# A change to a kernel

A Trainium2 kernel in raw Bass. Each change is traced through the code before it is run; then its result is given, and at the end why.

## The inputs

From the reference program:

~~~python
kernel_name = 'mk_dlrm_tower_d1_rec_r8_4f7285'
~~~

The reference program's inputs, by name, type and shape:

~~~text
r_dense_features: float32 [2048, 128]
ids: int32 [2048, 26]
tbl_0: float32 [1250, 128]
tbl_1: float32 [125000, 128]
tbl_2: float32 [1250, 128]
tbl_3: float32 [1000, 128]
tbl_4: float32 [1250, 128]
tbl_5: float32 [1000, 128]
tbl_6: float32 [1250, 128]
tbl_7: float32 [1250, 128]
tbl_8: float32 [1250, 128]
tbl_9: float32 [1250, 128]
tbl_10: float32 [1000, 128]
tbl_11: float32 [1250, 128]
tbl_12: float32 [1000, 128]
tbl_13: float32 [12500, 128]
tbl_14: float32 [1250, 128]
tbl_15: float32 [1000, 128]
tbl_16: float32 [1000, 128]
tbl_17: float32 [1250, 128]
tbl_18: float32 [1000, 128]
tbl_19: float32 [12500, 128]
tbl_20: float32 [12500, 128]
tbl_21: float32 [1250, 128]
tbl_22: float32 [1250, 128]
tbl_23: float32 [12500, 128]
tbl_24: float32 [12500, 128]
tbl_25: float32 [12500, 128]
W_top1: float32 [607, 512]
b_top1: float32 [512]
W_top2: float32 [512, 256]
b_top2: float32 [256]
W_top3: float32 [256, 1]
~~~

## The kernel

This version passes the check below.

~~~python
import concourse.bass as bass
from concourse import mybir
from contextlib import ExitStack
P = 128
QUAD = 32
def dlrm_tower_kernel(nc, dense, ids, tables, W1, b1, W2, b2, W3, y):
    fp32, fp32r, fp16, i32 = mybir.dt.float32, mybir.dt.float32r, mybir.dt.float16, mybir.dt.int32
    ALU = mybir.AluOpType
    ACT = mybir.ActivationFunctionType
    B, D = dense.shape
    F = len(tables)
    N = F + 1
    H1, H2 = W2.shape
    TILES = B // P
    PAIRS = TILES // 2
    PAIR_ROWS = N * (N - 1) // 2
    LANES = P // QUAD
    MQ = -(-(N - 1) // LANES)
    Z = MQ + 1
    UNITS = 4
    UG = P // LANES // UNITS
    BANK = 512
    HC1, HC2 = H1 // P, H2 // P
    LOOKUP = (13, 16, 19, 4, 11)
    GROUPS = ((0, 1, 2, 3), (5, 6, 7, 8), (20, 21, 22, 23), (9, 10, 14, 17), (12, 15, 18), (24, 25, 26))
    NG, GROUP, NL = len(GROUPS), len(GROUPS[0]), len(LOOKUP)
    assert sorted(LOOKUP + sum(GROUPS, ())) == list(range(N)) and GROUPS[0][0] == 0
    ROWS = tables[LOOKUP[0] - 1].shape[0]
    assert all(tables[n - 1].shape[0] == ROWS for n in LOOKUP)
    LC = -(-ROWS // P)
    LP = ROWS // LC
    assert LP * LC == ROWS
    JOBS = [(0, 1), (2,), (3,), (4,)]
    JOB_OF = {x: g for g, job in enumerate(JOBS) for x in job}
    SLOT = {x: job.index(x) for job in JOBS for x in job}
    assert sorted(JOB_OF) == list(range(NL))
    NJ = len(JOBS)
    SHARE = 8
    OHB = 4
    def runs(features):
        out, a = [], 0
        while a < len(features):
            e = a + 1
            step = features[e] - features[a] if e < len(features) else 1
            while e < len(features) and step > 0 and features[e] - features[e - 1] == step:
                e += 1
            out.append((a, features[a], features[e - 1] + 1, step if e > a + 1 else 1, e - a))
            a = e
        return out
    def columns(q):
        return min(MQ, N - 1 - MQ * q)
    def pair_row(n, m):
        return D + n * (2 * N - n - 1) // 2 + (m - n - 1)
    pair_runs = []
    for n in range(N - 1):
        for q in range(LANES):
            lo = max(0, n - MQ * q)
            if lo < columns(q):
                pair_runs.append((n, lo, columns(q), q))
    def uses_of(jobs):
        first = [("T", 0, k) for k in range(NG)]
        second = [("T", 1, k) for k in range(NG)]
        if not jobs:
            return first + second
        return first + [("J", 0)] + second + [("J", g) for g in range(1, NJ)]
    PRO = [("J", g) for g in range(NJ)]
    STEADY = len(uses_of(True))
    assert len(PRO) % 2 == 0 and STEADY % 2 == 0
    ctx = ExitStack()
    with ctx:
        def sb(name, shape, dt=fp32):
            return ctx.enter_context(nc.sbuf_tensor(name, shape, dt))
        def pb(name, shape):
            return ctx.enter_context(nc.psum_tensor(name, shape, fp32))
        def sem(name):
            return ctx.enter_context(nc.semaphore(name))
        ident = sb("ident", [P, P])
        ident16 = sb("ident16", [P, P], fp16)
        w_dense = sb("w_dense", [D, H1])
        w_dense2 = sb("w_dense2", [D, H1])
        w1_h = sb("w1_h", [P, Z, H1])
        w1_l = sb("w1_l", [P, Z, H1])
        w2_sb = sb("w2_sb", [P, HC1, H2])
        w3_sb = sb("w3_sb", [P, HC2])
        b1_sb = sb("b1_sb", [P, HC1])
        b2_sb = sb("b2_sb", [P, HC2])
        early = sb("early", [P, 3 * LC * D])
        stage = early[0:LP, :].rearrange("p (x c) -> p x c", x=3)
        tab_h = sb("tab_h", [LP, NL, LC, D])
        tab_l = sb("tab_l", [LP, NL, LC, D])
        row_i = sb("row_i", [LP, LC], i32)
        row = sb("row", [LP, LC])
        ids_all = sb("ids_all", [P, TILES, F], i32)
        ids16 = sb("ids16", [P, NL, TILES], fp16)
        onehot = sb("onehot", [LP, OHB, LC, 2 * P])
        stash = sb("stash", [D, NL, 2 * P])
        idx = sb("idx", [P, 2, F], i32)
        emb = sb("emb", [P, 2, NG, GROUP, D])
        featT = sb("featT", [D, 2, P, QUAD])
        z_raw = early[:, 0:Z * 2 * P].rearrange("p (z s) -> p z s", z=Z)
        z_h = sb("z_h", [P, Z, 2 * P])
        z_l = sb("z_l", [P, Z, 2 * P])
        h1 = early[:, Z * 2 * P:(Z + HC1) * 2 * P].rearrange("p (c s) -> p c s", c=HC1)
        h2 = sb("h2", [P, HC2, 2 * P])
        w_pair = featT[:, 1].rearrange("p s f -> p (s f)")[:, 0:MQ * H1].rearrange("p (m h) -> p m h", m=MQ)
        y_sb = sb("y_sb", [P, TILES])
        ps_t = pb("ps_t", [P, 2, BANK])
        ps_g = pb("ps_g", [P, 2, UG, P])
        ps_m = pb("ps_m", [P, BANK])
        ps_id = pb("ps_id", [P, 2, 2 * P])
        s_wd, s_wp, s_w2, s_ids = sem("s_wd"), sem("s_wp"), sem("s_w2"), sem("s_ids")
        s_stage = [sem(f"s_stage{x}") for x in range(3)]
        s_gather = [[sem(f"s_gather{b}_{k}") for k in range(NG)] for b in range(2)]
        s_idx = [sem(f"s_idx{b}") for b in range(2)]
        s_dense = [sem(f"s_dense{b}") for b in range(2)]
        s_open = sem("s_open")
        s_out = sem("s_out")
        s_zero, s_zero_feat, s_ident0, s_ident, s_ident16, s_row0, s_row, s_ids16, s_wsum = (
            sem(n) for n in ("s_zero", "s_zero_feat", "s_ident0", "s_ident", "s_ident16", "s_row0", "s_row",
                             "s_ids16", "s_wsum"))
        s_w1_h, s_w1_l, s_zero_z = sem("s_w1_h"), sem("s_w1_l"), sem("s_zero_z")
        s_tab_h, s_tab_l = sem("s_tab_h"), sem("s_tab_l")
        s_tr, s_gram, s_p1, s_p2, s_py = (sem(n) for n in ("s_tr", "s_gram", "s_p1", "s_p2", "s_py"))
        s_id, s_looked = sem("s_id"), sem("s_looked")
        s_use_v, s_use_a, s_dt = sem("s_use_v"), sem("s_use_a"), sem("s_dt")
        s_onehot, s_placed = sem("s_onehot"), sem("s_placed")
        s_gram_v, s_gram_a = sem("s_gram_v"), sem("s_gram_a")
        s_z_h, s_z_l = sem("s_z_h"), sem("s_z_l")
        s_h1, s_h2, s_y = sem("s_h1"), sem("s_h2"), sem("s_y")
        block = ctx.enter_context(nc.Block())
        dense_t = dense.rearrange("(p t) d -> t p d", t=TILES)
        ids_t = ids.rearrange("(p t) f -> t p f", t=TILES)
        def unit_move(b, u, j, q):
            c = columns(q)
            m0 = (N - 1) * j + MQ * q
            s0 = b * P + u * UG * LANES + j
            return (z_raw[QUAD * q:QUAD * (q + 1), 0:c, s0:s0 + LANES * (UG - 1) + 1:LANES]
                    .rearrange("p m g -> p g m"),
                    ps_g[QUAD * j:QUAD * (j + 1), u % 2, :, m0:m0 + c])
        def group_moves(bank, b, k):
            return [(featT[:, b, :, f0:end:step].rearrange("p s f -> p f s"),
                     ps_t[:, bank, a * P:(a + n) * P].rearrange("p (f s) -> p f s", s=P))
                    for a, f0, end, step, n in runs(GROUPS[k])]
        def stash_moves(b):
            return [(featT[:, b, :, f0:end:step].rearrange("p s f -> p f s"),
                     stash[:, a:a + n, b * P:(b + 1) * P])
                    for a, f0, end, step, n in runs(LOOKUP)]
        def job_move(bank, g):
            n = len(JOBS[g])
            return (stash[:, JOBS[g][0]:JOBS[g][0] + n, :].rearrange("p x s -> p (x s)"),
                    ps_t[:, bank, 0:n * 2 * P])
        def all_pairs(eng, pair):
            pair(0, True, True)
            with eng.Fori(1, PAIRS - 1) as i:
                pair(i, False, True)
            pair(PAIRS - 1, False, False)
        def place(use, i, jobs):
            p = uses_of(jobs).index(use)
            return p % 2, len(PRO) // 2 + STEADY // 2 * i + p // 2
        def transposed(i, b, k):
            return (2 * i + b) * NG + k + 1
        def looked_up(g, r):
            return NL * r + JOBS[g][-1] + 1
        def z_raw_free(eng, i, b):
            if isinstance(i, int) and i == 0:
                eng.wait_ge(s_tab_h, NL)
                eng.wait_ge(s_tab_l, NL)
            else:
                eng.wait_ge(s_z_h, 2 * i + b - 1)
                eng.wait_ge(s_z_l, 2 * i + b - 1)
        @block.sync
        def _(sp):
            def load_tile(i, b):
                sp.dma_start(idx[:, b, :], ids_t[2 * i + b]).then_inc(s_idx[b], 16)
                sp.dma_start(emb[:, b, 0, 0, :], dense_t[2 * i + b]).then_inc(s_dense[b], 16)
            def load_table(x):
                if x >= 3:
                    sp.wait_ge(s_tab_h, x - 2)
                    sp.wait_ge(s_tab_l, x - 2)
                sp.dma_start(stage[:, x % 3, :],
                             tables[LOOKUP[x] - 1].rearrange("(p c) d -> p (c d)", c=LC)).then_inc(s_stage[x % 3], 16)
            load_tile(0, 0)
            sp.dma_start(ids_all[:], ids.rearrange("(p t) f -> p t f", t=TILES)).then_inc(s_ids, 16)
            load_table(0)
            load_table(1)
            load_tile(0, 1)
            load_table(2)
            sp.dma_start(w_dense[:], W1[0:D, :]).then_inc(s_wd, 16)
            sp.dma_start(w_dense2[:], W1[D + PAIR_ROWS:D + PAIR_ROWS + D, :]).then_inc(s_wd, 16)
            sp.wait_ge(s_zero, 1)
            for z, (n, lo, hi, q) in enumerate(pair_runs):
                if z % SHARE == 0 and 3 + z // SHARE < NL:
                    load_table(3 + z // SHARE)
                r = pair_row(n, 1 + MQ * q + lo)
                part = QUAD * q + n
                sp.dma_start(w_pair[part:part + 1, lo:hi, :],
                             W1[r:r + hi - lo, :].rearrange("(a r) h -> a r h", a=1)).then_inc(s_wp, 16)
            sp.dma_start(w2_sb[:], W2.rearrange("(c p) n -> p c n", p=P)).then_inc(s_w2, 16)
            with nc.allow_non_contiguous_dma(reason="bias and last-layer vectors, 4 bytes a partition"):
                sp.dma_start(b1_sb[:], b1.rearrange("(c p) -> p c", p=P)).then_inc(s_w2, 16)
                sp.dma_start(b2_sb[:], b2.rearrange("(c p) -> p c", p=P)).then_inc(s_w2, 16)
                sp.dma_start(w3_sb[:], W3.rearrange("(c p) o -> p (c o)", p=P)).then_inc(s_w2, 16)
            def pair(i, jobs):
                for b in range(2):
                    sp.wait_ge(s_tr, transposed(i - 1, b, NG - 1))
                    load_tile(i, b)
            with sp.Fori(1, PAIRS) as i:
                pair(i, True)
            sp.wait_ge(s_y, PAIRS)
            sp.dma_start(y.rearrange("(p t) o -> p (t o)", t=TILES), y_sb[:]).then_inc(s_out, 16)
            sp.wait_ge(s_out, 16)
        @block.gpsimd
        def _(pool):
            pool.memset(ident[:], 0.0).then_inc(s_ident0, 1)
            pool.wait_ge(s_ident0, 1)
            pool.affine_select(out=ident[:], in_=ident[:], compare_op=ALU.not_equal, fill=1.0, base=0,
                               pattern=[[-1, P]], channel_multiplier=1).then_inc(s_ident, 1)
            pool.iota(row_i[:], pattern=[[1, LC]], base=0, channel_multiplier=LC).then_inc(s_row0, 1)
            pool.memset(w_pair[:], 0.0).then_inc(s_zero, 1)
            def tile(i, b):
                pool.wait_ge(s_idx[b], 16 * (i + 1))
                pool.sem_inc(s_open, 1)
                for k in range(NG):
                    for x, n in enumerate(GROUPS[k]):
                        if n:
                            pool.indirect_dma_start(
                                emb[:, b, k, x, :], None, tables[n - 1][:, :],
                                bass.IndirectOffsetOnAxis(ap=idx[:, b, n - 1:n], axis=0),
                            ).then_inc(s_gather[b][k], 16)
            for b in range(2):
                tile(0, b)
            with pool.Fori(1, PAIRS) as i:
                for b in range(2):
                    tile(i, b)
        @block.vector
        def _(dve):
            nc.vector.memset(featT[:, 0, :, N:QUAD], 0.0).then_inc(s_zero_feat, 1)
            dve.wait_ge(s_row0, 1)
            nc.vector.tensor_copy(row[:], row_i[:]).then_inc(s_row, 1)
            dve.wait_ge(s_ident, 1)
            nc.vector.tensor_copy(ident16[:], ident[:]).then_inc(s_ident16, 1)
            dve.wait_ge(s_ids, 16)
            for x, n in enumerate(LOOKUP):
                nc.vector.tensor_copy(ids16[:, x, :], ids_all[:, :, n - 1]).then_inc(s_ids16, 1)
            dve.wait_ge(s_row, 1)
            def one_hots(x, r):
                dve.wait_ge(s_id, NJ * r + JOB_OF[x] + 1)
                before = NL * r + x - OHB + 1 if x >= OHB else NL * (r - 1) + (x + OHB if x + OHB < NL else x) + 1
                if x >= OHB or not (isinstance(r, int) and r == 0):
                    dve.wait_ge(s_looked, before)
                for c in range(LC):
                    last = nc.vector.tensor_scalar(onehot[:, x % OHB, c, :].bitcast(fp32r), ps_id[0:LP, SLOT[x], :],
                                                   row[:, c:c + 1], None, ALU.is_equal)
                last.then_inc(s_onehot, 1)
            def evacuate(use, i, jobs):
                bank, _ = place(use, i, jobs)
                if bank:
                    return
                if use[0] == "J":
                    dve.wait_ge(s_looked, looked_up(use[1], i + 1))
                    dve.wait_ge(s_placed, 2 * (i + 1))
                    nc.vector.tensor_copy(*job_move(0, use[1])).then_inc(s_use_v, 1)
                    return
                _, b, k = use
                dve.wait_ge(s_tr, transposed(i, b, k))
                if k == 0:
                    z_raw_free(dve, i, b)
                    nc.vector.tensor_copy(z_raw[:, MQ, b * P:(b + 1) * P], ps_t[:, 0, 0:P]).then_inc(s_dt, 1)
                for move in group_moves(0, b, k):
                    last = nc.vector.tensor_copy(*move)
                last.then_inc(s_use_v, 1)
            def gram(i, b, units):
                t = 2 * i + b
                if units[0] == 0:
                    z_raw_free(dve, i, b)
                for u in units:
                    dve.wait_ge(s_gram, t * UNITS + u + 1)
                    for j in (0, 1):
                        for q in range(LANES):
                            last = nc.vector.tensor_copy(*unit_move(b, u, j, q))
                    last.then_inc(s_gram_v, 1)
            def split(i, b):
                cols = slice(b * P, (b + 1) * P)
                dve.wait_ge(s_z_h, 2 * i + b + 1)
                nc.vector.tensor_tensor(z_l[:, :, cols].bitcast(fp32r), z_raw[:, :, cols], z_h[:, :, cols],
                                        ALU.subtract).then_inc(s_z_l, 1)
            for g in range(NJ):
                for x in JOBS[g]:
                    one_hots(x, 0)
                for x in JOBS[g]:
                    dve.wait_ge(s_stage[x % 3], 16 * (x // 3 + 1))
                    dve.wait_ge(s_tab_h, x + 1)
                    nc.vector.tensor_tensor(tab_l[:, x].rearrange("p c d -> p (c d)").bitcast(fp32r), stage[:, x % 3, :],
                                            tab_h[:, x].rearrange("p c d -> p (c d)"), ALU.subtract).then_inc(s_tab_l, 1)
                if g % 2:
                    dve.wait_ge(s_looked, looked_up(g - 1, 0))
                    nc.vector.tensor_copy(*job_move(0, g - 1)).then_inc(s_use_v, 1)
            dve.wait_ge(s_tab_l, NL)
            for mm in range(MQ):
                for q in range(LANES):
                    if mm == columns(q):
                        nc.vector.memset(z_raw[QUAD * q:QUAD * (q + 1), mm:MQ, :], 0.0).then_inc(s_zero_z, 1)
            dve.wait_ge(s_wd, 32)
            nc.vector.tensor_tensor(w_dense[:], w_dense[:], w_dense2[:], ALU.add).then_inc(s_wsum, 1)
            def evacuate_tile(i, b, jobs, g):
                for k in range(NG):
                    evacuate(("T", b, k), i, jobs)
                    if jobs and k % 2 == 0 and k // 2 < len(JOBS[g]):
                        one_hots(JOBS[g][k // 2], i + 1)
            def pair(i, first, jobs):
                evacuate_tile(i, 0, jobs, 0)
                if first:
                    dve.wait_ge(s_wsum, 1)
                    dve.wait_ge(s_w1_h, 2)
                    nc.vector.tensor_tensor(w1_l[:, MQ, :].bitcast(fp32r), w_dense[:], w1_h[:, MQ, :], ALU.subtract)
                    nc.vector.tensor_tensor(w1_l[:, 0:MQ, :].bitcast(fp32r), w_pair, w1_h[:, 0:MQ, :],
                                            ALU.subtract).then_inc(s_w1_l, 1)
                    dve.wait_ge(s_w1_l, 1)
                    nc.vector.memset(featT[:, 1, :, N:QUAD], 0.0).then_inc(s_zero_feat, 1)
                if jobs:
                    one_hots(JOBS[1][0], i + 1)
                    evacuate(("J", 0), i, jobs)
                    for x in JOBS[1][1:]:
                        one_hots(x, i + 1)
                gram(i, 0, range(UNITS))
                evacuate_tile(i, 1, jobs, 2)
                if jobs:
                    evacuate(("J", 1), i, jobs)
                    for x in JOBS[3]:
                        one_hots(x, i + 1)
                split(i, 0)
                gram(i, 1, (0, 1))
                if jobs:
                    evacuate(("J", 2), i, jobs)
                gram(i, 1, (2, 3))
                split(i, 1)
                if jobs:
                    evacuate(("J", 3), i, jobs)
            all_pairs(dve, pair)
        @block.scalar
        def _(act):
            for x in range(NL):
                act.wait_ge(s_stage[x % 3], 16 * (x // 3 + 1))
                nc.scalar.copy(tab_h[:, x].rearrange("p c d -> p (c d)").bitcast(fp32r),
                               stage[:, x % 3, :]).then_inc(s_tab_h, 1)
                if x == JOBS[2][-1]:
                    act.wait_ge(s_looked, looked_up(1, 0))
                    nc.scalar.copy(*job_move(1, 1)).then_inc(s_use_a, 1)
            act.wait_ge(s_looked, looked_up(3, 0))
            nc.scalar.copy(*job_move(1, 3)).then_inc(s_use_a, 1)
            def evacuate(use, i, jobs):
                bank, _ = place(use, i, jobs)
                if not bank:
                    return
                if use[0] == "J":
                    act.wait_ge(s_looked, looked_up(use[1], i + 1))
                    act.wait_ge(s_placed, 2 * (i + 1))
                    nc.scalar.copy(*job_move(1, use[1])).then_inc(s_use_a, 1)
                    return
                _, b, k = use
                act.wait_ge(s_tr, transposed(i, b, k))
                if k == 0:
                    z_raw_free(act, i, b)
                    nc.scalar.copy(z_raw[:, MQ, b * P:(b + 1) * P], ps_t[:, 1, 0:P]).then_inc(s_dt, 1)
                for move in group_moves(1, b, k):
                    last = nc.scalar.copy(*move)
                last.then_inc(s_use_a, 1)
            def gram(i, b, units):
                t = 2 * i + b
                if units[0] == 0:
                    z_raw_free(act, i, b)
                for u in units:
                    act.wait_ge(s_gram, t * UNITS + u + 1)
                    for j in (2, 3):
                        for q in range(LANES):
                            last = nc.scalar.copy(*unit_move(b, u, j, q))
                    last.then_inc(s_gram_a, 1)
            def move_stash(b):
                for move in stash_moves(b):
                    last = nc.scalar.copy(*move)
                last.then_inc(s_placed, 1)
            def split(i, b):
                t = 2 * i + b
                cols = slice(b * P, (b + 1) * P)
                if isinstance(i, int) and i == 0:
                    act.wait_ge(s_zero_z, 1)
                else:
                    act.wait_ge(s_p1, 2 * i)
                act.wait_ge(s_dt, t + 1)
                act.wait_ge(s_gram_v, (t + 1) * UNITS)
                act.wait_ge(s_gram_a, (t + 1) * UNITS)
                nc.scalar.copy(z_h[:, :, cols].bitcast(fp32r), z_raw[:, :, cols]).then_inc(s_z_h, 1)
            def relu1(i, half):
                act.wait_ge(s_p1, 2 * i + half + 1)
                for c in range(HC1 // 2):
                    c1 = HC1 // 2 * half + c
                    last = nc.scalar.activation(h1[:, c1, :], ps_m[:, c * 2 * P:(c + 1) * 2 * P], ACT.Relu,
                                                bias=b1_sb[:, c1:c1 + 1])
                last.then_inc(s_h1, 1)
            def relu2(i):
                act.wait_ge(s_p2, i + 1)
                for c in range(HC2):
                    last = nc.scalar.activation(h2[:, c, :], ps_m[:, c * 2 * P:(c + 1) * 2 * P], ACT.Relu,
                                                bias=b2_sb[:, c:c + 1])
                last.then_inc(s_h2, 1)
            def take_y(i):
                act.wait_ge(s_py, i + 1)
                nc.scalar.copy(y_sb[:, bass.ds(2 * i, 2)], ps_m[:, 0:2]).then_inc(s_y, 1)
            def pair(i, first, jobs):
                act.wait_ge(s_use_v, len(PRO) // 2 + STEADY // 2 * i)
                act.wait_ge(s_use_a, len(PRO) // 2 + STEADY // 2 * i)
                if not first:
                    act.wait_ge(s_gram, 2 * i * UNITS)
                evacuate(("T", 0, 0), i, jobs)
                evacuate(("T", 0, 1), i, jobs)
                move_stash(0)
                if not first:
                    move_stash(1)
                for k in range(2, NG - 1):
                    evacuate(("T", 0, k), i, jobs)
                if not first:
                    relu1(i - 1, 0)
                evacuate(("T", 0, NG - 1), i, jobs)
                if first:
                    act.wait_ge(s_wsum, 1)
                    nc.scalar.copy(w1_h[:, MQ, :].bitcast(fp32r), w_dense[:]).then_inc(s_w1_h, 1)
                    act.wait_ge(s_wp, 16 * len(pair_runs))
                    nc.scalar.copy(w1_h[:, 0:MQ, :].bitcast(fp32r), w_pair).then_inc(s_w1_h, 1)
                    act.wait_ge(s_w1_l, 1)
                    move_stash(1)
                else:
                    relu1(i - 1, 1)
                gram(i, 0, range(UNITS))
                split(i, 0)
                for k in range(NG - 2):
                    evacuate(("T", 1, k), i, jobs)
                if not first:
                    relu2(i - 1)
                for k in (NG - 2, NG - 1):
                    evacuate(("T", 1, k), i, jobs)
                if jobs:
                    evacuate(("J", 1), i, jobs)
                if first:
                    act.wait_ge(s_w2, 64)
                else:
                    take_y(i - 1)
                gram(i, 1, (0, 1))
                gram(i, 1, (2, 3))
                split(i, 1)
                if jobs:
                    evacuate(("J", 3), i, jobs)
            all_pairs(act, pair)
            for half in range(2):
                relu1(PAIRS - 1, half)
            relu2(PAIRS - 1)
            take_y(PAIRS - 1)
        @block.tensor
        def _(pe):
            pe.wait_ge(s_ident16, 1)
            pe.wait_ge(s_ids16, NL)
            def spread_ids(g, r):
                if g >= 1 or not (isinstance(r, int) and r == 0):
                    pe.wait_ge(s_onehot, NL * r + JOBS[g][0])
                for x in JOBS[g]:
                    for b in range(2):
                        last = nc.tensor.matmul(ps_id[:, SLOT[x], b * P:(b + 1) * P],
                                                ids16[:, x, bass.ds(2 * r + b, 1)].to_broadcast([P, P]),
                                                ident16[:], start=True, stop=True)
                last.then_inc(s_id, 1)
            def lookup(g, r, bank, freed, some=(0, 1)):
                if some[0] == 0 and not (isinstance(freed, int) and freed == 0):
                    pe.wait_ge(s_use_a if bank else s_use_v, freed)
                for x in JOBS[g][some[0]:some[-1] + 1]:
                    if isinstance(r, int) and r == 0:
                        pe.wait_ge(s_tab_h, x + 1)
                        pe.wait_ge(s_tab_l, x + 1)
                    pe.wait_ge(s_onehot, NL * r + x + 1)
                    out = ps_t[:, bank, SLOT[x] * 2 * P:(SLOT[x] + 1) * 2 * P]
                    for c in range(LC):
                        for part in (tab_h, tab_l):
                            last = nc.tensor.matmul(out, part[:, x, c, :].bitcast(fp32r),
                                                    onehot[:, x % OHB, c, :].bitcast(fp32r),
                                                    start=(c == 0 and part is tab_h),
                                                    stop=(c == LC - 1 and part is tab_l))
                    last.then_inc(s_looked, 1)
            def job(g, i, some=(0, 1)):
                bank, freed = place(("J", g), i, True)
                lookup(g, i + 1, bank, freed, some)
            def transposes(i, b, jobs, groups):
                for k in groups:
                    bank, freed = place(("T", b, k), i, jobs)
                    pe.wait_ge(s_use_a if bank else s_use_v, freed)
                    if k == 0:
                        pe.wait_ge(s_dense[b], 16 * (i + 1))
                    pe.wait_ge(s_gather[b][k], 16 * (len(GROUPS[k]) - (k == 0)) * (i + 1))
                    for x in range(len(GROUPS[k])):
                        last = nc.tensor.transpose(ps_t[:, bank, x * P:(x + 1) * P], emb[:, b, k, x, :], ident[:])
                    last.then_inc(s_tr, 1)
            def gram(i, b, units, jobs):
                t = 2 * i + b
                if units[0] == 0:
                    for k in (NG - 2, NG - 1):
                        bank, freed = place(("T", b, k), i, jobs)
                        pe.wait_ge(s_use_a if bank else s_use_v, freed + 1)
                    pe.wait_ge(s_placed, t + 1)
                    if isinstance(t, int) and t < 2:
                        pe.wait_ge(s_zero_feat, t + 1)
                for u in units:
                    if not isinstance(t, int) or t * UNITS + u >= 2:
                        pe.wait_ge(s_gram_v, t * UNITS + u - 1)
                        pe.wait_ge(s_gram_a, t * UNITS + u - 1)
                    for g in range(UG):
                        s0 = (u * UG + g) * LANES
                        last = nc.tensor.matmul(ps_g[:, u % 2, g, 0:LANES * (N - 1)],
                                                featT[:, b, s0:s0 + LANES, :],
                                                featT[:, b, s0:s0 + LANES, 1:N], start=True, stop=True)
                    last.then_inc(s_gram, 1)
            def layer1(i, c):
                half, slot = divmod(c, HC1 // 2)
                if slot == 0:
                    if half:
                        pe.wait_ge(s_h1, 2 * i + 1)
                    elif not isinstance(i, int) or i:
                        pe.wait_ge(s_y, i)
                    pe.wait_ge(s_z_h, 2 * i + 2)
                    pe.wait_ge(s_z_l, 2 * i + 2)
                cols = slice(c * P, (c + 1) * P)
                products = [(w, z, zz) for zz in range(Z) for w, z in ((w1_h, z_h), (w1_h, z_l), (w1_l, z_h))]
                for k, (w, z, zz) in enumerate(products):
                    last = nc.tensor.matmul(ps_m[:, slot * 2 * P:(slot + 1) * 2 * P], w[:, zz, cols].bitcast(fp32r),
                                            z[:, zz, :].bitcast(fp32r), start=(k == 0), stop=(k == len(products) - 1))
                if slot == HC1 // 2 - 1:
                    last.then_inc(s_p1, 1)
            def layer2(i, c2):
                if c2 == 0:
                    pe.wait_ge(s_h1, 2 * i + 2)
                for c in range(HC1):
                    last = nc.tensor.matmul(ps_m[:, c2 * 2 * P:(c2 + 1) * 2 * P], w2_sb[:, c, c2 * P:(c2 + 1) * P],
                                            h1[:, c, :], start=(c == 0), stop=(c == HC1 - 1))
                if c2 == HC2 - 1:
                    last.then_inc(s_p2, 1)
            def layer3(i):
                pe.wait_ge(s_h2, i + 1)
                for b in range(2):
                    for c2 in range(HC2):
                        last = nc.tensor.matmul(ps_m[:, b:b + 1], h2[:, c2, b * P:(b + 1) * P], w3_sb[:, c2:c2 + 1],
                                                start=(c2 == 0), stop=(c2 == HC2 - 1))
                last.then_inc(s_py, 1)
            spread_ids(0, 0)
            for g in range(NJ):
                if g + 1 < NJ:
                    spread_ids(g + 1, 0)
                lookup(g, 0, g % 2, g // 2)
            def pair(i, first, jobs):
                if jobs:
                    spread_ids(0, i + 1)
                transposes(i, 0, jobs, (0, 1))
                if not first:
                    layer1(i - 1, 0)
                transposes(i, 0, jobs, (2, 3))
                if not first:
                    layer1(i - 1, 1)
                transposes(i, 0, jobs, range(4, NG))
                if jobs:
                    job(0, i, (0,))
                if not first:
                    layer1(i - 1, 2)
                if jobs:
                    spread_ids(1, i + 1)
                    job(0, i, (1,))
                if not first:
                    layer1(i - 1, 3)
                gram(i, 0, range(UNITS), jobs)
                if jobs:
                    spread_ids(2, i + 1)
                transposes(i, 1, jobs, (0, 1))
                if not first:
                    layer2(i - 1, 0)
                transposes(i, 1, jobs, (2, 3))
                if not first:
                    layer2(i - 1, 1)
                transposes(i, 1, jobs, range(4, NG))
                if jobs:
                    job(1, i)
                    spread_ids(3, i + 1)
                if not first:
                    layer3(i - 1)
                gram(i, 1, (0, 1), jobs)
                if jobs:
                    job(2, i)
                gram(i, 1, (2, 3), jobs)
                if jobs:
                    job(3, i)
                if first:
                    pe.wait_ge(s_w1_h, 2)
                    pe.wait_ge(s_w1_l, 1)
                    pe.wait_ge(s_w2, 64)
            all_pairs(pe, pair)
            for c in range(HC1):
                layer1(PAIRS - 1, c)
            for c2 in range(HC2):
                layer2(PAIRS - 1, c2)
            layer3(PAIRS - 1)
_F = 26
_INS = (['r_dense_features', 'ids'] + [f'tbl_{f}' for f in range(_F)]
        + ['W_top1', 'b_top1', 'W_top2', 'b_top2', 'W_top3'])
def kernel(**inputs):
    import numpy as _np
    import concourse.bacc as _bacc
    from concourse import mybir as _mybir
    from concourse.bass_utils import run_bass_kernel_spmd as _run
    nc = _bacc.Bacc("TRN2", target_bir_lowering=False, num_devices=1)
    arrays, args = {}, []
    for name in _INS:
        a = _np.ascontiguousarray(inputs[name])
        arrays[f"in_{name}_dram"] = a
        args.append(nc.dram_tensor(f"in_{name}_dram", a.shape, _mybir.dt.from_np(a.dtype), kind="ExternalInput").ap())
    batch = inputs['r_dense_features'].shape[0]
    out = nc.dram_tensor("out_0_dram", (batch, 1), _mybir.dt.float32, kind="ExternalOutput").ap()
    dlrm_tower_kernel(nc, args[0], args[1], args[2:2 + _F], *args[2 + _F:], out)
    r = _run(nc, [arrays], core_ids=[0])
    return r.results[0]["out_0_dram"]
~~~

## The check

Each version is built for the chip and then run in the instruction-level simulator with its race detector on. The run must end, and the outputs must be finite and agree with the reference within bounds. A version can fail by a data race, a semaphore race, a deadlock, NaN or inf, wrong values, a read of memory that it has not written, or a refusal by the build. The simulator fills memory that was never written with NaN and refuses most reads of bytes that still belong to an earlier tile.

## Change 1, to the kernel above

~~~diff
--- before.py
+++ after.py
@@ -35,6 +35,7 @@
     SLOT = {x: job.index(x) for job in JOBS for x in job}
     assert sorted(JOB_OF) == list(range(NL))
     NJ = len(JOBS)
+    NEXT = 45
     SHARE = 8
     OHB = 4
     def runs(features):
@@ -157,6 +158,8 @@
         def place(use, i, jobs):
             p = uses_of(jobs).index(use)
             return p % 2, len(PRO) // 2 + STEADY // 2 * i + p // 2
+        def gathers(k):
+            return sum(n > 0 for n in GROUPS[k])
         def transposed(i, b, k):
             return (2 * i + b) * NG + k + 1
         def looked_up(g, r):
@@ -170,8 +173,14 @@
                 eng.wait_ge(s_z_l, 2 * i + b - 1)
         @block.sync
         def _(sp):
-            def load_tile(i, b):
+            def load_idx(i, b):
+                if not isinstance(i, int) or i:
+                    for k in range(NG):
+                        sp.wait_ge(s_gather[b][k], 16 * gathers(k) * i)
                 sp.dma_start(idx[:, b, :], ids_t[2 * i + b]).then_inc(s_idx[b], 16)
+            def load_dense(i, b):
+                if not isinstance(i, int) or i:
+                    sp.wait_ge(s_tr, transposed(i - 1, b, NG - 1))
                 sp.dma_start(emb[:, b, 0, 0, :], dense_t[2 * i + b]).then_inc(s_dense[b], 16)
             def load_table(x):
                 if x >= 3:
@@ -179,11 +188,13 @@
                     sp.wait_ge(s_tab_l, x - 2)
                 sp.dma_start(stage[:, x % 3, :],
                              tables[LOOKUP[x] - 1].rearrange("(p c) d -> p (c d)", c=LC)).then_inc(s_stage[x % 3], 16)
-            load_tile(0, 0)
+            load_idx(0, 0)
+            load_dense(0, 0)
             sp.dma_start(ids_all[:], ids.rearrange("(p t) f -> p t f", t=TILES)).then_inc(s_ids, 16)
             load_table(0)
             load_table(1)
-            load_tile(0, 1)
+            load_idx(0, 1)
+            load_dense(0, 1)
             load_table(2)
             sp.dma_start(w_dense[:], W1[0:D, :]).then_inc(s_wd, 16)
             sp.dma_start(w_dense2[:], W1[D + PAIR_ROWS:D + PAIR_ROWS + D, :]).then_inc(s_wd, 16)
@@ -191,6 +202,8 @@
             for z, (n, lo, hi, q) in enumerate(pair_runs):
                 if z % SHARE == 0 and 3 + z // SHARE < NL:
                     load_table(3 + z // SHARE)
+                if z == NEXT:
+                    load_idx(1, 0)
                 r = pair_row(n, 1 + MQ * q + lo)
                 part = QUAD * q + n
                 sp.dma_start(w_pair[part:part + 1, lo:hi, :],
@@ -200,12 +213,14 @@
                 sp.dma_start(b1_sb[:], b1.rearrange("(c p) -> p c", p=P)).then_inc(s_w2, 16)
                 sp.dma_start(b2_sb[:], b2.rearrange("(c p) -> p c", p=P)).then_inc(s_w2, 16)
                 sp.dma_start(w3_sb[:], W3.rearrange("(c p) o -> p (c o)", p=P)).then_inc(s_w2, 16)
-            def pair(i, jobs):
-                for b in range(2):
-                    sp.wait_ge(s_tr, transposed(i - 1, b, NG - 1))
-                    load_tile(i, b)
-            with sp.Fori(1, PAIRS) as i:
-                pair(i, True)
+            load_dense(1, 0)
+            with sp.Fori(1, PAIRS - 1) as i:
+                load_idx(i, 1)
+                load_dense(i, 1)
+                load_idx(i + 1, 0)
+                load_dense(i + 1, 0)
+            load_idx(PAIRS - 1, 1)
+            load_dense(PAIRS - 1, 1)
             sp.wait_ge(s_y, PAIRS)
             sp.dma_start(y.rearrange("(p t) o -> p (t o)", t=TILES), y_sb[:]).then_inc(s_out, 16)
             sp.wait_ge(s_out, 16)
@@ -218,6 +233,8 @@
             pool.iota(row_i[:], pattern=[[1, LC]], base=0, channel_multiplier=LC).then_inc(s_row0, 1)
             pool.memset(w_pair[:], 0.0).then_inc(s_zero, 1)
             def tile(i, b):
+                if not isinstance(i, int) or i:
+                    pool.wait_ge(s_tr, transposed(i - 1, b, NG - 1))
                 pool.wait_ge(s_idx[b], 16 * (i + 1))
                 pool.sem_inc(s_open, 1)
                 for k in range(NG):
@@ -302,13 +319,22 @@
                         nc.vector.memset(z_raw[QUAD * q:QUAD * (q + 1), mm:MQ, :], 0.0).then_inc(s_zero_z, 1)
             dve.wait_ge(s_wd, 32)
             nc.vector.tensor_tensor(w_dense[:], w_dense[:], w_dense2[:], ALU.add).then_inc(s_wsum, 1)
-            def evacuate_tile(i, b, jobs, g):
-                for k in range(NG):
-                    evacuate(("T", b, k), i, jobs)
-                    if jobs and k % 2 == 0 and k // 2 < len(JOBS[g]):
-                        one_hots(JOBS[g][k // 2], i + 1)
             def pair(i, first, jobs):
-                evacuate_tile(i, 0, jobs, 0)
+                evacuate(("T", 0, 0), i, jobs)
+                evacuate(("T", 0, 1), i, jobs)
+                if jobs:
+                    one_hots(JOBS[0][0], i + 1)
+                evacuate(("T", 0, 2), i, jobs)
+                evacuate(("T", 0, 3), i, jobs)
+                if jobs:
+                    one_hots(JOBS[0][1], i + 1)
+                evacuate(("T", 0, 4), i, jobs)
+                evacuate(("T", 0, 5), i, jobs)
+                if jobs:
+                    one_hots(JOBS[1][0], i + 1)
+                    evacuate(("J", 0), i, jobs)
+                    one_hots(JOBS[2][0], i + 1)
+                gram(i, 0, range(UNITS))
                 if first:
                     dve.wait_ge(s_wsum, 1)
                     dve.wait_ge(s_w1_h, 2)
@@ -317,24 +343,16 @@
                                             ALU.subtract).then_inc(s_w1_l, 1)
                     dve.wait_ge(s_w1_l, 1)
                     nc.vector.memset(featT[:, 1, :, N:QUAD], 0.0).then_inc(s_zero_feat, 1)
-                if jobs:
-                    one_hots(JOBS[1][0], i + 1)
-                    evacuate(("J", 0), i, jobs)
-                    for x in JOBS[1][1:]:
-                        one_hots(x, i + 1)
-                gram(i, 0, range(UNITS))
-                evacuate_tile(i, 1, jobs, 2)
+                for k in range(NG):
+                    evacuate(("T", 1, k), i, jobs)
                 if jobs:
                     evacuate(("J", 1), i, jobs)
-                    for x in JOBS[3]:
-                        one_hots(x, i + 1)
+                    one_hots(JOBS[3][0], i + 1)
                 split(i, 0)
-                gram(i, 1, (0, 1))
+                gram(i, 1, range(UNITS))
+                split(i, 1)
                 if jobs:
                     evacuate(("J", 2), i, jobs)
-                gram(i, 1, (2, 3))
-                split(i, 1)
-                if jobs:
                     evacuate(("J", 3), i, jobs)
             all_pairs(dve, pair)
         @block.scalar
@@ -421,6 +439,11 @@
                 if not first:
                     relu1(i - 1, 0)
                 evacuate(("T", 0, NG - 1), i, jobs)
+                if jobs:
+                    evacuate(("J", 0), i, jobs)
+                if not first:
+                    relu1(i - 1, 1)
+                gram(i, 0, range(UNITS))
                 if first:
                     act.wait_ge(s_wsum, 1)
                     nc.scalar.copy(w1_h[:, MQ, :].bitcast(fp32r), w_dense[:]).then_inc(s_w1_h, 1)
@@ -428,26 +451,21 @@
                     nc.scalar.copy(w1_h[:, 0:MQ, :].bitcast(fp32r), w_pair).then_inc(s_w1_h, 1)
                     act.wait_ge(s_w1_l, 1)
                     move_stash(1)
-                else:
-                    relu1(i - 1, 1)
-                gram(i, 0, range(UNITS))
                 split(i, 0)
-                for k in range(NG - 2):
+                for k in range(NG):
                     evacuate(("T", 1, k), i, jobs)
                 if not first:
                     relu2(i - 1)
-                for k in (NG - 2, NG - 1):
-                    evacuate(("T", 1, k), i, jobs)
                 if jobs:
                     evacuate(("J", 1), i, jobs)
                 if first:
                     act.wait_ge(s_w2, 64)
                 else:
                     take_y(i - 1)
-                gram(i, 1, (0, 1))
-                gram(i, 1, (2, 3))
+                gram(i, 1, range(UNITS))
                 split(i, 1)
                 if jobs:
+                    evacuate(("J", 2), i, jobs)
                     evacuate(("J", 3), i, jobs)
             all_pairs(act, pair)
             for half in range(2):
@@ -492,7 +510,7 @@
                     pe.wait_ge(s_use_a if bank else s_use_v, freed)
                     if k == 0:
                         pe.wait_ge(s_dense[b], 16 * (i + 1))
-                    pe.wait_ge(s_gather[b][k], 16 * (len(GROUPS[k]) - (k == 0)) * (i + 1))
+                    pe.wait_ge(s_gather[b][k], 16 * gathers(k) * (i + 1))
                     for x in range(len(GROUPS[k])):
                         last = nc.tensor.transpose(ps_t[:, bank, x * P:(x + 1) * P], emb[:, b, k, x, :], ident[:])
                     last.then_inc(s_tr, 1)
@@ -561,18 +579,17 @@
                 if not first:
                     layer1(i - 1, 1)
                 transposes(i, 0, jobs, range(4, NG))
-                if jobs:
-                    job(0, i, (0,))
                 if not first:
                     layer1(i - 1, 2)
                 if jobs:
                     spread_ids(1, i + 1)
-                    job(0, i, (1,))
+                    job(0, i)
+                    spread_ids(2, i + 1)
                 if not first:
                     layer1(i - 1, 3)
                 gram(i, 0, range(UNITS), jobs)
                 if jobs:
-                    spread_ids(2, i + 1)
+                    spread_ids(3, i + 1)
                 transposes(i, 1, jobs, (0, 1))
                 if not first:
                     layer2(i - 1, 0)
@@ -582,14 +599,11 @@
                 transposes(i, 1, jobs, range(4, NG))
                 if jobs:
                     job(1, i)
-                    spread_ids(3, i + 1)
                 if not first:
                     layer3(i - 1)
-                gram(i, 1, (0, 1), jobs)
+                gram(i, 1, range(UNITS), jobs)
                 if jobs:
                     job(2, i)
-                gram(i, 1, (2, 3), jobs)
-                if jobs:
                     job(3, i)
                 if first:
                     pe.wait_ge(s_w1_h, 2)
~~~

### Trace

1. The hunks in order.
- Constant `NEXT = 45`, helper `gathers(k)`.
- SP: `load_tile` is split into `load_idx` (waits `s_gather[b][k]`) and `load_dense` (waits `s_tr`). `load_idx(1, 0)` is issued inside the `pair_runs` loop, and the steady loop is reshaped. Buffers `idx`, `emb`; semaphores `s_idx`, `s_dense`.
- Pool `tile`: a new wait on `s_tr`.
- Vector `pair`: one-hots move earlier, `evacuate(("J", 0))` and `gram(i, 0)` now precede the `first` block (`w1_l`, zeroing of `featT[:, 1]`), and J2 moves after both splits. Semaphores `s_w1_l`, `s_placed`, `s_id`, `s_onehot`, `s_gram_v`.
- Scalar `pair`: `gram(i, 0)` moves ahead of the `first` block with its `move_stash(1)`; `relu2` moves; no-op calls for J0 and J2 are added.
- Tensor: `gathers` in the wait; `job(0)` whole, `spread_ids(2)` and `spread_ids(3)` earlier, `gram(i, 1)` whole. PSUM: `ps_id`, `ps_t`, `ps_g`.

2. `gathers`. GROUPS[0] = (0,1,2,3) gives 3, and the others give 4, 4, 4, 3, 3. The old `len(GROUPS[k]) - (k == 0)` gives the same counts, so the PE waits keep their values.

3. Does `z == NEXT` ever hold? N = 27 and MQ = 7, so the column counts are 7, 7, 7, 5. Runs per q are 7 (n 0..6), 14, 21 and 26 (n up to 25), 68 in all. z = 45 occurs once.
There `load_idx(1, 0)` waits for `s_gather[0][k]` at 16*gathers(k)*1. Pool's `tile(0, 0)` makes those increments after `s_idx[0] >= 16`, which the first SP DMA supplies. The `idx` slot is overwritten only after its gathers have landed; the Trainium skill says of DMAs that the full semaphore increment means all data has landed.

4. SP coverage. `load_dense(1,0)` follows the weights. The loop for i = 1..PAIRS-2 gives idx(i,1), dense(i,1), idx(i+1,0), dense(i+1,0). The tail gives idx and dense of (PAIRS-1, 1). Every (i, b) is loaded once and in rising order per semaphore.
Can `s_idx[0]` reach 32 before Pool's wait for 16 has been passed? The second load waits for gathers issued after that wait, so no.

5. Pool's `emb` write for tile (i, b) now waits `s_tr >= transposed(i-1, b, NG-1)` itself. For (1, 0) that is 0 + 5 + 1 = 6, the last transpose of tile (0, 0). The earlier order came through SP's wait before loading `idx`; the wait has moved to Pool and still protects `emb`.

6. Places in a steady pair: T0 k at p = 0..5, J0 at 6, T1 k at 7..12, J1 13, J2 14, J3 15. J0 and J2 use bank 0 (Vector); J1 and J3 use bank 1 (Scalar). Scalar's added J0 and J2 calls return at `if not bank: return`; Vector's J1 and J3 calls do likewise.

7. Pair 0 on Vector, with first = True and jobs = True. T0 0, 2, 4 raise `s_use_v` from 2 to 5. `one_hots(0, 1)` and `one_hots(1, 1)` need `s_id >= 5`, from `spread_ids(0, 1)` at the start of the PE pair. `one_hots(2, 1)` needs `s_id >= 6`, from `spread_ids(1, 1)`, which waits `s_onehot >= 7`; the prologue gives 5 and x = 0, 1 give 7. All of these are met.

8. Next on Vector comes `evacuate(("J", 0), i, jobs)`, bank 0. It waits `s_looked >= looked_up(0, 1)` = 5 + 1 + 1 = 7. The PE's `job(0, 0)` waits `s_use_v >= 2 + 0 + 3 = 5` and `s_onehot >= 7`, both present, so it makes `s_looked` 7.
Then comes `dve.wait_ge(s_placed, 2 * (i + 1))`, which is 2. Who supplies two increments? Only `move_stash` increments `s_placed`, once per call.

9. Scalar in pair 0. After T0 0 and T0 1 it runs `move_stash(0)`, so `s_placed` = 1. `if not first: move_stash(1)` is skipped. The remaining `move_stash(1)` stands in the `first` block, after `gram(i, 0, range(UNITS))` and after `act.wait_ge(s_w1_l, 1)`.
`s_w1_l` is incremented only by Vector's `first` block, which the change puts after `evacuate(("J", 0))` and `gram(i, 0)`. Vector therefore waits for a move that itself waits for a later Vector instruction. This is a cycle.

10. Could Scalar reach that block by another route? Before it, Scalar's `gram(0, 0)` needs `s_gram` 1 to 4. The PE's `gram(0, 0)` needs `s_use_v >= 5`, `s_use_a >= 5`, `s_placed >= 1` and `s_zero_feat >= 1`, all met, so units 0 and 1 issue. Unit 2 waits `s_gram_v >= 1`, which Vector gives only after J0.
The PE stops at unit 2 and Scalar stops waiting for `s_gram >= 3`. A second cycle closes, Vector -> Scalar -> PE -> Vector. Even with that one absent, the `s_w1_l` link of step 9 remains.

11. The passing order avoided this: Vector's `first` block came right after the T0 evacuations and before J0, and Scalar's `move_stash(1)` came before its `gram(0, 0)`. So both links are new.

12. Could a race be met before the stop? `ps_id` is rewritten by `spread_ids(2, 1)` only after `s_onehot >= 8`, meaning one-hot x = 2 has read it. Both `idx` rewrites are guarded (step 3). The `one_hots(2, 1)` slot 2 waits `s_looked >= 3`, its prologue lookup.
In `featT[:, 1]`, `w_pair` is not overwritten, since Scalar cannot reach `move_stash(1)` and Vector cannot reach T1. No earlier fault is found.

13. Remaining places. `spread_ids(3)` waits `s_onehot >= 5r + 4`, given by `one_hots(3)`, which is after J0 on Vector. In pairs with i > 0 both stash moves are early on Scalar, so `s_placed` reaches 2(i+1) and the new order closes. `gram(i, 1)` whole before J2 keeps the unit counts. The new operands are all old ones, with no new shapes or space.

14. Weighing. The stop in pair 0 is certain on every schedule: `s_placed` stays at 1 against a wait for 2, and its only remaining producer needs `s_w1_l` from behind that wait. The forecast is a deadlock in the first pair, with no output written.

Verdict before the run: it deadlocks (chance of passing: 2 in 100).

### Result

The version deadlocked.

~~~text
DeadlockException: Deadlock detected!
simulate(): machine quiescent with 18 timeline(s) still parked — deadlock:
  core 0 I-1151: parked on SemWait { wait: SyncWait { sync_type: semaphore, id: 140, ant_name: Some("s_gram"), wait_mode: sem_ge_imm, wait_value: Some(3), wait_reg: None }, receive_overhead_ns: 8 }
  core 0 I-1789: parked on SemWait { wait: SyncWait { sync_type: semaphore, id: 151, ant_name: Some("s_gram_v"), wait_mode: sem_ge_imm, wait_value: Some(1), wait_reg: None }, receive_overhead_ns: 12 }
  core 0 I-2864: parked on SemWait { wait: SyncWait { sync_type: semaphore, id: 139, ant_name: Some("s_tr"), wait_mode: sem_ge_reg, wait_value: None, wait_reg: Some("SP_tmp_182") }, receive_overhead_ns: 0 }
[cut]
~~~

## Trying a fix

Steps 8 to 10 found it: the parked waits `s_gram` 3 (Scalar) and `s_gram_v` 1 (Tensor unit 2) are step 10's cycle. Pair 0's J0 must follow both `gram(i, 0)` and the increment of `s_w1_l`. The message is cut; Vector's line is not shown.

~~~diff
--- before.py
+++ after.py
@@ -333,5 +333,6 @@
                 if jobs:
                     one_hots(JOBS[1][0], i + 1)
-                    evacuate(("J", 0), i, jobs)
+                    if not first:
+                        evacuate(("J", 0), i, jobs)
                     one_hots(JOBS[2][0], i + 1)
                 gram(i, 0, range(UNITS))
@@ -344,4 +345,5 @@
                     dve.wait_ge(s_w1_l, 1)
                     nc.vector.memset(featT[:, 1, :, N:QUAD], 0.0).then_inc(s_zero_feat, 1)
+                    evacuate(("J", 0), i, jobs)
                 for k in range(NG):
                     evacuate(("T", 1, k), i, jobs)
~~~

In pair 0 Vector now finishes `gram(i, 0)` and increments `s_w1_l` before J0 waits for `s_placed` 2, so Scalar can reach `move_stash(1)`. J0 still precedes `("T", 1, 1)`, the next use of bank 0, so the `s_use_v` counts hold. Later pairs keep the changed order. The remaining risk is a fault hidden so far, in the split SP loads or in the steady pairs; a recount of their waits finds none. Chance of passing: 87 in 100.

The patched version passed the check.

The run confirms that the deadlock is gone and that no race, wrong value or second fault hides behind it in the simulator; the patched version was not run on a chip. The patch cures the fault. It gives up, in pair 0 alone, J0's place ahead of `gram(i, 0)`. The words "must follow both" of the try hold only while both `first` blocks keep their changed places. Another place to mend is both `first` blocks together, put back ahead of J0 and the grams, which takes back more of the change and was not run.

## Why change 1 failed

The rule is the code's own order of waits: a counted increment must not stand behind something that the waiting engine issues only after its wait. The passing kernel was protected by having Vector's `first` block ahead of J0 and Scalar's second stash move ahead of its gram. The Trainium skill on debugging hangs lists unsatisfiable semaphore waits as a cause of hangs, so a chip would stop too (not run).

The trace in hindsight. The forecast was right, and steps 8 to 10 decided it. Recounted and holding: 68 runs in step 3, bank places in step 6, `s_looked` 7 in step 8, and use counts of 5 in step 10. The deadlock left step 13 open, since the run stopped in the first pair. The patched version passed with the race detector on, which supports steps 3 to 5 for the new SP loads and step 13 for the steady order, though no run tested those hunks alone.

To carry over. When evacuations or stash moves are reordered across engines, trace the one-time branch of the first pair separately: check that each producer of a counted semaphore is not itself waiting on something that the waiting engine issues later.
